# A change to a kernel

A Trainium2 kernel in raw Bass. Each change is traced through the code before it is run; then its result is given, and at the end why.

## The inputs

The reference program's inputs, by name, type and shape:

~~~text
x: float32 [32, 64, 256]
ctx_2048: float32 [32, 64, 256]
mask_BxS2_bf1: bool [32, 64]
L0_attn_wq: float32 [256, 256]
L0_attn_bq: float32 [256]
L0_attn_wk: float32 [256, 256]
L0_attn_bk: float32 [256]
L0_attn_wv: float32 [256, 256]
L0_attn_bv: float32 [256]
L0_attn_wo: float32 [256, 256]
L0_attn_bo: float32 [256]
L0_xattn_Wq: float32 [256, 256]
L0_xattn_Wk: float32 [256, 64]
L0_xattn_Wv: float32 [256, 64]
L0_xattn_Wo: float32 [256, 256]
L0_ffn_gate_w: float32 [8, 256]
L0_ffn_w_gate: float32 [8, 256, 176]
L0_ffn_w_up: float32 [8, 256, 176]
L0_ffn_w_down: float32 [8, 176, 256]
L0_ffn_shgate_w: float32 [256]
L0_ffn_shw_gate: float32 [256, 352]
L0_ffn_shw_up: float32 [256, 352]
L0_ffn_shw_down: float32 [352, 256]
~~~

## The kernel

This version passes the check below. Parts that the changes do not touch are left out, as marked.

~~~python
from contextlib import ExitStack
import numpy as np
import concourse.bass as bass
from concourse import mybir
F32 = mybir.dt.float32
U32 = mybir.dt.uint32
I32 = mybir.dt.int32
U8 = mybir.dt.uint8
BF16 = mybir.dt.bfloat16
F32R = mybir.dt.float32r
ALU = mybir.AluOpType
ACT = mybir.ActivationFunctionType
AX = mybir.AxisListType
P = 128
B, S, D = 32, 64, 256
TILES = B * S // P
KC = D // P
HEADS, DH = 16, 16
GROUPS = 4
SEQS = P // S
HALF = HEADS // 2
NE, H = 8, 176
HC = H // 2
HS = 352
HS_LAST = HS - 2 * P
ROUTE = NE + 1
SLOT_TILES = 2 * TILES + NE - 1
SPARE = SLOT_TILES * P + 2
REGION = B * S + P
ZERO_ROW = NE * REGION
# ... lines 31 to 37 stand in the diff
CHOICE_COLS = sum(CHOICE_PARTS.values())
W_GU = 0
W_DOWN = W_GU + NE * KC * 2 * H
W_SHGATE = W_DOWN + NE * 2 * D
W_SHUP = W_SHGATE + KC * HS
W_SHDOWN = W_SHUP + KC * HS
W_END = W_SHDOWN + 3 * D
FIRST_SPLIT = 1
W_PARTS = 14
WARM_UP = 7
W_PART = -(-W_END // (2 * W_PARTS)) * 2
W_ALL = W_PART * W_PARTS
STEADY = range(6, TILES - 2)
LN_EPS = 1e-5
DEN_EPS = 1e-8
BIG = float(np.finfo(np.float32).max)
def wait(eng, sem, count):
    if isinstance(count, int) and count <= 0:
        return
    eng.wait_ge(sem, count)
def has(t, ahead):
    return not isinstance(t, int) or 0 <= t + ahead < TILES
def splits(t):
    return not isinstance(t, int) or 0 <= t - FIRST_SPLIT < W_PARTS
def attention_iterations(eng, body, last, before_0, before_1):
    for t in range(-1, STEADY.start):
        if t == 0:
            before_0()
        if t == 1:
            before_1()
        body(t, t % 2)
    with eng.Fori(0, len(STEADY) // 2) as pair:
        t = STEADY.start + 2 * pair
        body(t, 0)
        body(t + 1, 1)
    for t in range(STEADY.stop, last):
        body(t, t % 2)
def spread(ap, axis, n):
    shape = list(ap.shape)
    shape[axis] = n
    return ap.broadcast_to(shape)
def build(nc, a, out):
    with ExitStack() as ctx:
        def sb(name, shape, dt=F32):
            return ctx.enter_context(nc.sbuf_tensor(name, shape, dt))
        def sem(name):
            return ctx.enter_context(nc.semaphore(name))
        ident = sb("ident", [P, P])
        neg_half = sb("neg_half", [P, 1])
        eps = sb("eps", [P, 1])
        early = sb("early", [P, 1])
        minus_one = sb("minus_one", [P, 1])
        quarter = sb("quarter", [P, 1])
        out_rows = sb("out_rows", [P, TILES])
        spare_rows = sb("spare_rows", [P, SLOT_TILES])
        rev8 = sb("rev8", [P, NE])
        not_first = [sb(f"not_first{b}", [P, NE, n + 1]) for b, (_, n) in enumerate(BATCHES)]
        iota_slot = sb("iota_slot", [P, SLOT_TILES])
        base = sb("base", [P, NE])
        base_tile = sb("base_tile", [P, NE])
        region_row = sb("region_row", [P, NE])
        ones8 = sb("ones8", [P, NE])
        before_b = sb("before_b", [P, P], BF16)
        ones_b = sb("ones_b", [P, P], BF16)
        zeros = sb("zeros", [P, ROW])
        w_hi = sb("w_hi", [P, W_ALL], F32R)
        w_lo = sb("w_lo", [P, W_ALL], F32R)
        x_all = sb("x_all", [P, TILES, D])
        st3 = sb("st3", [P, 6])
        mv3 = sb("mv3", [P, 2])
        neg_mean3 = sb("neg_mean3", [P, 1])
        ve3 = sb("ve3", [P, 1])
        rs3 = sb("rs3", [P, TILES])
        nb3 = sb("nb3", [P, TILES])
        xn3 = sb("xn3", [P, D])
        x_send = sb("x_send", [P, TILES, ROW])
        lg = sb("lg", [P, TILES, NE + 1])
        lgs = sb("lgs", [P, TILES, NE])
        pe8 = sb("pe8", [P, TILES, NE])
        psum8 = sb("psum8", [P, TILES])
        hot = sb("hot", [P, 2, TILES, NE])
        tops = sb("tops", [P, 2, TILES])
        choice1 = sb("choice1", [P, CHOICE_COLS * BATCHES[1][1]])
        count1 = sb("count1", [P, NE * (2 * BATCHES[1][1] + 1)])
        hot_b = sb("hot_b", [P, 2, TILES * NE], BF16)
        upto = [sb(f"upto{b}", [P, NE, n + 1]) for b, (_, n) in enumerate(BATCHES)]
# ... lines 124 to 233 left out
        names = """x_first x_second x_rest w_kv b_kv w_q w_cross const_in ident_in heads_in mask_in ctx_in0 ctx_in1 w_out consts_v consts_p early_exp
# ... lines 235 to 243 left out
            s_xT_mm s_xh_ready s_xl_ready s_gate_mm s_up_mm
            s_th_ready s_gg_ready s_h_ready hT_mm s_hh_ready s_hl_ready s_down_mm x3_ready
            xs_in0 xs_in1 xs_in2 xs_in3
            e_xT_mm e_xh_ready e_xl_ready gu_mm e_th_ready e_gg_ready e_h_ready e_hT_mm e_hh_ready e_hl_ready
# ... lines 248 to 250 left out
        sm = {n: sem(n) for n in names.split()}
# ... lines 252 to 261 left out
        def _(sp):
# ... lines 263 to 286 left out
            for b in range(len(BATCHES)):
# ... lines 288 to 323 left out
            sp.wait_ge(sm["sent0"], 2 * 16 * BATCHES[0][1])
# ... lines 325 to 332 left out
            sp.wait_ge(sm["sent1"], 2 * 16 * BATCHES[1][1])
# ... lines 334 to 354 left out
        def _(pool):
# ... lines 356 to 359 left out
                pool.wait_ge(mv_sem, n)
                nc.gpsimd.tensor_tensor(ve, mv, eps[:, :], ALU.add).then_inc(ve_sem, 1)
                pool.wait_ge(ve_sem, n)
                nc.gpsimd.tensor_tensor(rs, ve, neg_half[:, :], ALU.pow).then_inc(rs_sem, 1)
            def rstd1(t):
                wait(pool, sm["ln1_done"], t)
                rstd(mv1[:, 1:2], st1[:, 0:1], rs1[:, :], sm["ln1_mv"], sm["ln1_ve"], sm["ln1_rs"], t + 1)
            def rstd2(t):
                wait(pool, sm["ln2_done"], t)
                rstd(mv2[:, 1:2], st2[:, 0:1], rs2[:, :], sm["ln2_mv"], sm["ln2_ve"], sm["ln2_rs"], t + 1)
            def rstd3(t):
                wait(pool, sm["ln3_rs"], t)
                rstd(mv3[:, 1:2], ve3[:, :], rs3[:, bass.ds(t, 1)], sm["ln3_mv"], sm["ln3_ve"], sm["ln3_rs"], t + 1)
                pool.wait_ge(sm["neg_mean_ready"], t + 1)
                pool.wait_ge(sm["ln3_rs"], t + 1)
                nc.gpsimd.tensor_tensor(nb3[:, bass.ds(t, 1)], neg_mean3[:, :], rs3[:, bass.ds(t, 1)], ALU.mult).then_inc(sm["ln3_nb"], 1)
            def add_bo(t):
                pool.wait_ge(sm["ln1_done"], t + 1)
                xt = x_all[:, bass.ds(t, 1), :].rearrange("p t d -> p (t d)")
                nc.gpsimd.tensor_tensor(xt, xt, bo[:, :], ALU.add).then_inc(sm["xbo_ready"], 1)
            def score_bias(t):
                wait(pool, sm["sc_ready"], t)
                ko = spread(key_off[:, bass.ds(t, 1), :], 1, HEADS)
                nc.gpsimd.tensor_tensor(bias_t[:, :].rearrange("p (h k) -> p h k", h=HEADS),
                                        alibi[:, :].rearrange("p (h k) -> p h k", h=HEADS), ko,
                                        ALU.add).then_inc(sm["bias_ready"], 1)
            def subtract_max(t):
                pool.wait_ge(sm["smax_ready"], t + 1)
                v = sc[:, :].rearrange("p (h k) -> p h k", h=HEADS)
                nc.gpsimd.tensor_tensor(v, v, spread(smax[:, :].rearrange("p (h o) -> p h o", o=1), 2, S),
                                        ALU.subtract).then_inc(sm["sub_ready"], 1)
            def split_low(c, half):
                pool.wait_ge(sm["w_hi_ready"], c + 1)
                cols = bass.ds(c * W_PART, W_PART)
                nc.gpsimd.tensor_tensor(w_lo[:, cols], w_stage[:, half, :], w_hi[:, cols].bitcast(F32),
                                        ALU.subtract).then_inc(sm["w_lo_ready"], 1)
            def row_ids():
                pool.wait_ge(sm["const_in"], 16 * W_CONST)
                nc.gpsimd.tensor_copy(x_send[:, :, D:D + 1].rearrange("p t o -> p (t o)"), out_rows[:, :]).then_inc(sm["ids_ready"], 1)
                nc.gpsimd.memset(x_send[:, :, D + 2:D + 3], 1.0).then_inc(sm["ids_ready"], 1)
            def send(t, b):
                pool.wait_ge(sm["pos_ready"], b + 1)
                pool.wait_ge(sm["fields_ready"], b + 1)
                pool.wait_ge(sm["ids_ready"], 2)
                pool.wait_ge(sm["row_ready"], t + 1)
                for r in range(2):
                    nc.gpsimd.indirect_dma_start(
                        out=xs_d[:, :], out_offset=bass.IndirectOffsetOnAxis(ap=pos[:, t, r:r + 1], axis=0),
                        in_=x_send[:, t, :], in_offset=None).then_inc(sm[f"sent{b}"], 16)
            def body(t, q):
                if has(t, -2):
                    subtract_max(t - 2)
                if has(t, 0):
                    add_bo(t)
                if has(t, -1):
                    score_bias(t - 1)
                if has(t, -3):
                    rstd3(t - 3)
                if has(t, 0):
                    rstd2(t)
                if has(t, 2):
                    rstd1(t + 2)
                if splits(t):
                    split_low(t - FIRST_SPLIT, 1 - q)
            nc.gpsimd.memset(zeros[:, :], 0.0).then_inc(sm["zeros_ready"], 1)
            rstd1(0)
            def before_0():
                pool.wait_ge(sm["w_out"], 16 * W_OUT)
            def before_1():
                pool.wait_ge(sm["mask_in"], 16 * W_MASK)
                pool.wait_ge(sm["consts_v"], 11)
                row_ids()
            attention_iterations(pool, body, TILES, before_0, before_1)
            subtract_max(TILES - 2)
            score_bias(TILES - 1)
            rstd3(TILES - 3)
            send(0, 0)
            send(1, 0)
            subtract_max(TILES - 1)
            rstd3(TILES - 2)
# ... lines 440 to 448 stand in the diff
                alone(pool, sm["pool_passed"])
# ... lines 450 to 456 stand in the diff
                nc.gpsimd.tensor_tensor(yg[:, k, :, 0, :], yg[:, k, :, 0, :], yg[:, k, :, 1, :], ALU.add).then_inc(sm["ysum_ready"], 1)
            for k in range(PAIRS):
                sum_y(k)
        @block.tensor
        def _(pe):
            T = nc.tensor
            def transpose_x(t):
                pe.wait_ge(sm["ln1_done"], t + 1)
                wait(pe, sm["xn2T_ready"], t - 1)
                for k in range(KC):
                    mm = T.transpose(ps[:, A0, k * P:(k + 1) * P], xn1[:, k * P:(k + 1) * P], ident[:, :])
                mm.then_inc(sm["xn1T_mm"], 1)
            def project_kv(t):
                pe.wait_ge(sm["xn1T_ready"], t + 1)
                if isinstance(t, int) and t == 0:
                    pe.wait_ge(sm["w_kv"], 16 * KC)
                for k in range(KC):
                    mm = T.matmul(ps[:, A2, :], xn1T[:, k, :], wkv[:, k, :], start=(k == 0), stop=(k == KC - 1))
                mm.then_inc(sm["kv_mm"], 1)
            def project_q(t):
                if isinstance(t, int) and t == 0:
                    pe.wait_ge(sm["w_q"], 16)
                for c in range(KC):
                    for k in range(KC):
                        mm = T.matmul(ps[:, A0, (KC + c) * P:(KC + c + 1) * P], wq[:, k, c * P:(c + 1) * P], xn1T[:, k, :],
                                      start=(k == 0), stop=(k == KC - 1))
                mm.then_inc(sm["q_mm"], 1)
            def key_value(t):
                pe.wait_ge(sm["kf_ready"], t + 1)
                pe.wait_ge(sm["v_ready"], t + 1)
                wait(pe, sm["x1_ready"], t)
                alone(pe, sm["pe_passed"])
                for s in range(SEQS):
                    rows = slice(s * S, (s + 1) * S)
                    for c in range(2):
                        for j in range(4):
                            g = c * 4 + j
                            mm = T.matmul(ps[32 * j:32 * j + 32, (A2, A1)[s], c * 33:c * 33 + 33],
                                          kf[rows, g * 32:g * 32 + 32], vo[rows, g, :], start=True, stop=True)
                mm.then_inc(sm["kvs_mm"], 1)
            def query_kv(t):
                pe.wait_ge(sm["kvs_ready"], t + 1)
                pe.wait_ge(sm["qf_ready"], t + 1)
                for c in range(2):
                    for s in range(SEQS):
                        mm = T.matmul(ps[s * S:(s + 1) * S, A1, c * (P + HALF):(c + 1) * (P + HALF)],
                                      qf[:, c, s * S:(s + 1) * S], kv_bd[:, s, c, :], start=True, stop=True)
                mm.then_inc(sm["numden_mm"], 1)
            def transpose_o(t):
                pe.wait_ge(sm["o_ready"], t + 1)
                for k in range(KC):
                    mm = T.transpose(ps[:, A1, k * P:(k + 1) * P], o[:, k * P:(k + 1) * P], ident[:, :])
                mm.then_inc(sm["oT_mm"], 1)
            def project_attn(t):
                pe.wait_ge(sm["oT_ready"], t + 1)
                for k in range(KC):
                    mm = T.matmul(ps[:, A1, 0:D], oT[:, k, :], wo[:, k, :], start=(k == 0), stop=(k == KC - 1))
                mm.then_inc(sm["attn_mm"], 1)
            def transpose_x2(t):
                pe.wait_ge(sm["q1_ready"], 2 * (t + 2 if has(t, 1) else t + 1))
                pe.wait_ge(sm["ln2_done"], t + 1)
                for k in range(KC):
                    mm = T.transpose(ps[:, A0, k * P:(k + 1) * P], xn2[:, k * P:(k + 1) * P], ident[:, :])
                mm.then_inc(sm["xn2T_mm"], 1)
            def project_ctx(t, q):
                pe.wait_ge(sm[f"ctx_in{q}"], 8 * (t - q) + 16)
                wait(pe, sm["sc_ready"], t)
                for k in range(KC):
                    T.matmul(ps[:, B2, 0:P], xwk[:, k, :], ctxT[:, q, k, :], start=(k == 0), stop=(k == KC - 1))
                for s in range(SEQS):
                    for r in range(2):
                        for k in range(KC):
                            mm = T.matmul(ps[r * S:(r + 1) * S, B2, 256 + s * S:256 + (s + 1) * S],
                                          ctxT[:, q, k, s * S:(s + 1) * S], xwv[:, k, :],
                                          start=(k == 0), stop=(k == KC - 1))
                mm.then_inc(sm["ckv_mm"], 1)
            def project_q2(t):
                pe.wait_ge(sm["xn2T_ready"], t + 1)
                wait(pe, sm["xn3T_ready"], t - 2)
                for c in range(KC):
# ... lines 537 to 599 left out
            def ranks(b):
                t0, n = BATCHES[b]
                bank = RANKS[b]
                hots = slice(t0 * NE, (t0 + n) * NE)
# ... lines 604 to 684 left out
            def shared_gate_up(t, p):
                pe.wait_ge(sm["s_xl_ready"], t + 1)
                wait(pe, sm["s_h_ready"], t - 1)
                shared_half(GT + p, W_SHGATE, p, sm["s_gate_mm"])
                shared_half(UP + p, W_SHUP, p, sm["s_up_mm"])
            def drain_gate(t):
                pe.wait_ge(sm["s_xl_ready"], t + 1)
                wait(pe, sm["x3_ready"], t)
                shared_half(A1, W_SHGATE, t % 2, sm["s_gate_mm"])
# ... lines 694 to 754 left out
            for t in range(DRAIN_SHARED, EARLY_SHARED):
# ... lines 756 to 758 left out
                if t + 1 < EARLY_SHARED:
# ... lines 760 to 777 left out
            def gate_up(i, p, e):
# ... lines 779 to 783 left out
                mm.then_inc(sm["gu_mm"], 1)
# ... lines 785 to 799 left out
            pe.wait_ge(sm["s_h_ready"], EARLY_SHARED - 1)
            transpose_slots(1, 1)
            shared_down(EARLY_SHARED - 2, 0)
            transpose_sh(EARLY_SHARED - 1, 1)
            expert = {}
            for i in range(SLOT_TILES + 2):
                p = i % 2
                late = EARLY_SHARED + i - SLOT_TILES
# ... lines 808 to 816 left out
                if i == 0:
                    shared_down(EARLY_SHARED - 1, 1)
                if i == 2:
                    pe.wait_ge(sm["x3_ready"], EARLY_SHARED)
# ... lines 821 to 833 left out
            for t in range(EARLY_SHARED + 2, TILES + 2):
# ... lines 835 to 842 left out
        def _(act):
# ... lines 844 to 903 left out
            def route_exp(b):
                t0, n = BATCHES[b]
                act.wait_ge(sm["lgs_ready"], b + 1)
                A.activation(pe8[:, t0:t0 + n, :], lgs[:, t0:t0 + n, :], ACT.Exp).then_inc(sm["pe8_ready"], 1)
            def shared_gates(b):
                t0, n = BATCHES[b]
                T = slice(t0, t0 + n)
# ... lines 911 to 973 left out
            def shared_tanh(t, bank):
                act.wait_ge(sm["s_gate_mm"], t + 1)
# ... lines 976 to 982 left out
            def shared(t, first, last):
                if t < last:
                    shared_tanh(t, GT + t % 2)
                if t + 1 < last:
                    shared_x_high(t + 1, (t + 1) % 2)
                if t - 1 >= first:
                    sh_high(t - 1, (t - 1) % 2)
# ... lines 990 to 1022 left out
            for t in range(DRAIN_SHARED, EARLY_SHARED):
                shared(t, DRAIN_SHARED, EARLY_SHARED)
# ... lines 1025 to 1027 left out
            def expert_tanh(i, p):
                act.wait_ge(sm["gu_mm"], i + 1)
# ... lines 1030 to 1051 left out
            sh_high(EARLY_SHARED - 1, 1)
            for i in range(SLOT_TILES - 3):
                experts(i, i % 4, i >= 1, i >= 2, True)
            for i in range(SLOT_TILES - 3, SLOT_TILES + 2):
                late = EARLY_SHARED + i - SLOT_TILES
# ... lines 1057 to 1072 left out
            for t in range(EARLY_SHARED + 2, TILES + 1):
                shared(t, 0, TILES)
        @block.vector
        def _(v):
# ... lines 1077 to 1111 left out
            def block_diagonal(t):
                v.wait_ge(sm["kvs_mm"], t + 1)
                wait(v, sm["numden_mm"], t)
                for s in range(SEQS):
# ... lines 1116 to 1120 left out
                    last = V.tensor_tensor(kv_bd[:, s, :, P:P + HALF],
# ... lines 1122 to 1200 left out
            def tiles_of(b):
                t0, n = BATCHES[b]
                return slice(t0, t0 + n), n
            def choice(b, name):
                n, at = BATCHES[b][1], 0
# ... lines 1206 to 1236 left out
            def route_hot(b):
                t0, n = BATCHES[b]
                T, n = tiles_of(b)
                V.tensor_copy(hot_b[:, :, t0 * NE:(t0 + n) * NE], hot[:, :, T, :].rearrange("p r t e -> p r (t e)")
# ... lines 1241 to 1252 left out
            def route_rows(b):
# ... lines 1254 to 1259 left out
                start = base[:, :] if b == 0 else upto[b - 1][:, :, BATCHES[b - 1][1]:].rearrange("p e o -> p (e o)")
# ... lines 1261 to 1272 left out
            def clear_rows():
                ends = upto[1][:, :, BATCHES[1][1]:].rearrange("p e o -> p (e o)")
                V.tensor_copy(zend_i[:, :], ends[0:1, :]).then_inc(sm["ends_ready"], 1)
            def slot_counts(b):
                ends = upto[b][:, :, BATCHES[b][1]:].rearrange("p e o -> p (e o)")
# ... lines 1278 to 1384 left out
                v.wait_ge(sm["s_th_ready"], t + 1)
                V.scalar_tensor_tensor(out=s_gg[:, :], in0=s_th[:, :], scalar=1.0, in1=ps[:, gate, 0:HS],
                                       op0=ALU.add, op1=ALU.mult).then_inc(sm["s_gg_ready"], 1)
                v.wait_ge(sm["s_gg_ready"], t + 1)
                v.wait_ge(sm["s_up_mm"], t + 1)
                wait(v, sm["hT_mm"], t - 1)
                V.scalar_tensor_tensor(out=s_h[:, p, :], in0=s_gg[:, :], scalar=sg4[:, bass.ds(t, 1)], in1=ps[:, up, 0:HS],
                                       op0=ALU.mult, op1=ALU.mult).then_inc(sm["s_h_ready"], 1)
            def sh_low(t, p, bank=HT):
                v.wait_ge(sm["s_hh_ready"], t + 1)
                V.tensor_tensor(s_hl[:, p, 0:2, :].rearrange("p c t -> p (c t)"), ps[:, bank, 0:2 * P],
                                s_hh[:, p, 0:2, :].rearrange("p c t -> p (c t)").bitcast(F32), ALU.subtract)
                V.tensor_tensor(s_hl[0:HS_LAST, p, 2, :], ps[0:HS_LAST, bank, 2 * P:3 * P],
                                s_hh[0:HS_LAST, p, 2, :].bitcast(F32), ALU.subtract).then_inc(sm["s_hl_ready"], 1)
            def residual3(t, bank=DN):
                v.wait_ge(sm["s_down_mm"], t + 1)
                V.tensor_tensor(xt(t), ps[:, bank, 0:D], xt(t), ALU.add).then_inc(sm["x3_ready"], 1)
            def shared(t):
                if t < EARLY_SHARED:
                    shared_h(t, t % 2, GT + t % 2, UP + t % 2)
                if t + 1 < EARLY_SHARED:
                    shared_x_low(t + 1, (t + 1) % 2)
                if t - 1 >= DRAIN_SHARED:
                    sh_low(t - 1, (t - 1) % 2)
                if t - 2 >= DRAIN_SHARED:
                    residual3(t - 2)
            shared_x_low(0, 0)
            route_expert(0, 0)
            route_top(0, 1)
            route_expert(0, 1)
            route_hot(0)
            residual2(13)
            ln3_stats(13)
            keep_logits(12)
            negate_mean3(13)
            route_rows(0)
            scale_values(14)
            v.wait_ge(sm["sg4_ready"], 1)
            shared_h(0, 0, A1, A2)
            route_weights(0)
            sh_low(0, 0, A0)
            score_add(15)
            score_max(15)
            residual2(14)
            ln3_stats(14)
            residual3(0, A1)
            shared_x_low(1, 1)
            negate_mean3(14)
            slot_counts(0)
            keep_logits(13)
            shared_h(1, 1, A1, A2)
            full_taken()
            scale_values(15)
            sh_low(1, 1, A0)
            keep_logits(14)
            residual2(15)
            ln3_stats(15)
            negate_mean3(15)
            residual3(1, A1)
            shared_x_low(2, 0)
            slot_table(0)
            shared_h(2, 0, A1, A2)
            keep_logits(15)
            route_scores(1)
            sh_low(2, 0, A0)
            route_softmax(1)
            route_top(1, 0)
            residual3(2, A1)
            shared_x_low(3, 1)
            route_expert(1, 0)
            route_top(1, 1)
            route_expert(1, 1)
            route_hot(1)
            shared(3)
            route_weights(1)
            shared(4)
            route_rows(1)
            clear_rows()
            shared(5)
            slot_counts(1)
# ... lines 1465 to 1471 stand in the diff
                                xh[:, p, :, :].rearrange("p c t -> p (c t)").bitcast(F32), ALU.subtract).then_inc(sm["e_xl_ready"], 1)
            def gate_half(i, p):
                v.wait_ge(sm["e_th_ready"], i + 1)
                V.scalar_tensor_tensor(out=e_gg[:, p, :], in0=e_th[:, p, :], scalar=1.0, in1=ps[:, EG + p, 0:H],
                                       op0=ALU.add, op1=ALU.mult).then_inc(sm["e_gg_ready"], 1)
            def up_half(i, p):
                v.wait_ge(sm["e_gg_ready"], i + 1)
                wait(v, sm["e_hT_mm"], i - 1)
                V.scalar_tensor_tensor(out=e_h[:, p, :], in0=e_gg[:, p, :], scalar=0.5, in1=ps[:, EG + p, H:2 * H],
                                       op0=ALU.mult, op1=ALU.mult).then_inc(sm["e_h_ready"], 1)
            def h_low(i, p):
                v.wait_ge(sm["e_hh_ready"], i + 1)
                V.tensor_tensor(e_hl[:, p, :, :].rearrange("p c t -> p (c t)"), ps[0:HC, EH + p, 0:2 * P],
                                e_hh[:, p, :, :].rearrange("p c t -> p (c t)").bitcast(F32), ALU.subtract).then_inc(sm["e_hl_ready"], 1)
            def choice_of(i):
                q = i % 4
                v.wait_ge(sm[f"xs_in{q}"], 4 * (i - q) + 16)
                V.tensor_tensor(second[:, i:i + 1], xs[:, q, D + 4:D + 5], slot_rev[:, i:i + 1], ALU.not_equal
                                ).then_inc(sm["second_ready"], 1)
            def id_and_weight(i):
                q = i % 4
                v.wait_ge(sm["second_ready"], i + 1)
                V.scalar_tensor_tensor(out=id_w[:, i, :], in0=xs[:, q, D + 2:D + 4], scalar=second[:, i:i + 1], in1=xs[:, q, D:D + 2],
                                       op0=ALU.mult, op1=ALU.add).then_inc(sm["id_w_ready"], 1)
            def rows_out(i):
                v.wait_ge(sm["id_w_ready"], i + 1)
                V.tensor_tensor(out_row[:, i:i + 1], id_w[:, i, 0:1], spare_rows[:, i:i + 1], ALU.max
                                ).then_inc(sm["out_row_ready"], 1)
            def experts(i):
                p = i % 2
                gate_half(i, p)
                if i + 1 < SLOT_TILES:
                    id_and_weight(i + 1)
                up_half(i, p)
                if i + 1 < SLOT_TILES:
                    rows_out(i + 1)
                if i >= 1:
                    h_low(i - 1, 1 - p)
                if i + 2 < SLOT_TILES:
                    slots_low(i + 2, p)
                    choice_of(i + 2)
            slots_low(0, 0)
            choice_of(0)
            slots_low(1, 1)
            choice_of(1)
            residual3(EARLY_SHARED - 2)
            sh_low(EARLY_SHARED - 1, 1)
            id_and_weight(0)
            rows_out(0)
            experts(0)
            residual3(EARLY_SHARED - 1)
            for i in range(1, SLOT_TILES):
                experts(i)
            shared_x_low(EARLY_SHARED, 0)
            shared_h(EARLY_SHARED, 0, GT, UP)
            h_low(SLOT_TILES - 1, (SLOT_TILES - 1) % 2)
            shared_x_low(EARLY_SHARED + 1, 1)
            shared_h(EARLY_SHARED + 1, 1, GT + 1, UP + 1)
            shared_x_low(EARLY_SHARED + 2, 0)
            sh_low(EARLY_SHARED, 0)
            def combine(k):
                v.wait_ge(sm["ysum_ready"], k + 1)
                v.wait_ge(sm["x3_ready"], 2 * k + 2)
                V.tensor_tensor(x_all[:, 2 * k:2 * k + 2, :], yg[:, k, :, 0, :], x_all[:, 2 * k:2 * k + 2, :], ALU.add
                                ).then_inc(sm["comb_ready"], 1)
            combined = {12: 1, 13: 3, 14: 5, 15: 7, 17: 8}
            done = 0
            for t in range(EARLY_SHARED + 2, TILES + 2):
                if t < TILES:
                    shared_h(t, t % 2, GT + t % 2, UP + t % 2)
                if t + 1 < TILES:
                    shared_x_low(t + 1, (t + 1) % 2)
                if t - 1 < TILES:
                    sh_low(t - 1, (t - 1) % 2)
                residual3(t - 2)
                while done < combined.get(t, 0):
                    combine(done)
                    done += 1
def kernel(**inputs):
    import concourse.bacc as _bacc
# ... lines 1552 to 1573 left out
    arrays = {
# ... lines 1575 to 1585 left out
        **{f"not_first{b}": np.tile((np.arange(NE * (n + 1)) % (n + 1) > 0).astype(np.float32), (P, 1))
           for b, (_, n) in enumerate(BATCHES)},
# ... lines 1588 to 1610 left out
~~~

## The check

Each version is built for the chip and then run in the instruction-level simulator with its race detector on. The run must end, and the outputs must be finite and agree with the reference within bounds. A version can fail by a data race, a semaphore race, a deadlock, NaN or inf, wrong values, a read of memory that it has not written, or a refusal by the build. The simulator fills memory that was never written with NaN and refuses most reads of bytes that still belong to an earlier tile.

## Change 1, to the kernel above

~~~diff
--- before.py
+++ after.py
@@ -31,7 +31,7 @@
 ROW = D + 5
 BATCHES = ((0, 12), (12, 4))
 DRAIN_SHARED = 3
-EARLY_SHARED = 8
+EARLY_SHARED = 10
 FULL_SLOTS = (2 * BATCHES[0][1] * P - NE * (P - 1) + P - 1) // P
 PAIRS = TILES // 2
 CHOICE_PARTS = {"nmx": 1, "prec": 1, "prob": NE, "is_top": NE, "top_e": 1, "gap": 11, "sum": 1, "w_second": 1}
@@ -440,9 +440,9 @@
             send(2, 0)
             send(3, 0)
             rstd3(TILES - 1)
-            for b, (t0, n) in enumerate(BATCHES):
-                for t in range(max(t0, 4), t0 + n):
-                    send(t, b)
+            for t in range(4, BATCHES[0][1]):
+                pool.wait_ge(sm["s_gate_mm"], t - 1)
+                send(t, 0)
             def scatter_out(i, q):
                 pool.wait_ge(sm["out_row_ready"], i + 1)
                 pool.wait_ge(sm["e_y_ready"], i + 1)
@@ -450,7 +450,12 @@
                 nc.gpsimd.indirect_dma_start(
                     out=y_d[:, :], out_offset=bass.IndirectOffsetOnAxis(ap=out_row[:, i:i + 1], axis=0),
                     in_=e_y[:, q, :], in_offset=None).then_inc(sm[f"ys_out{q}"], 16)
-            for i in range(SLOT_TILES):
+            for n, t in enumerate(range(BATCHES[1][0], TILES)):
+                pool.wait_ge(sm["gu_mm"], n + 1)
+                send(t, 1)
+                if n >= 1:
+                    scatter_out(n - 1, (n - 1) % 4)
+            for i in range(BATCHES[1][1] - 1, SLOT_TILES):
                 scatter_out(i, i % 4)
             def sum_y(k):
                 pool.wait_ge(sm[f"y_in{k}"], 16)
@@ -1465,7 +1470,8 @@
             v.wait_ge(sm["sg4_ready"], 2)
             shared(6)
             slot_table(1)
-            shared(7)
+            for t in range(7, EARLY_SHARED):
+                shared(t)
             def slots_low(i, p):
                 v.wait_ge(sm["e_xh_ready"], i + 1)
                 V.tensor_tensor(xl[:, p, :, :].rearrange("p c t -> p (c t)"), ps[:, EX + p, 0:D],
~~~

### Trace

1. The diff by hunk.
   - Hunk 1: `EARLY_SHARED` goes from 8 to 10. It sets loop bounds on PE, ACT and DVE, and the late tile numbers `EARLY_SHARED + i - SLOT_TILES`.
   - Hunk 2: Pool sends of tiles 4..11 (batch 0) get a wait on `s_gate_mm` of `t - 1`; the batch 1 sends leave this loop.
   - Hunk 3: sends of tiles 12..15 wait on `gu_mm` and alternate with `scatter_out(0..2)`; the remaining scatters start at 3.
   - Hunk 4: DVE's `shared(7)` becomes `shared(7..9)`.

2. Constants. `TILES` = 16, `SLOT_TILES` = 32 + 7 = 39, and batches are 0..11 and 12..15. `FULL_SLOTS` = (3072 - 8*127 + 127)//128 = 2183//128 = 17, and does not depend on `EARLY_SHARED`. No buffer shape printed uses `EARLY_SHARED`, so space does not grow.

3. Parity. Several calls fix a half: `sh_low(EARLY_SHARED - 1, 1)`, `shared_down(EARLY_SHARED - 2, 0)`, `transpose_sh(EARLY_SHARED - 1, 1)`, `shared_x_low(EARLY_SHARED, 0)`. Do they still name the half that the loops use? Tile 9 is odd and uses 1, tile 8 is even and uses 0, tile 10 uses 0, tile 11 uses 1. 8 and 10 have the same parity, so every fixed half and `GT`/`UP` bank still matches.

4. DVE coverage of shared tiles. Before the experts, `shared_h` covers tiles 0, 1, 2 by hand, 3..6 by calls, and now 7, 8, 9. Trip 8: `shared_h(8, 0)`, `shared_x_low(9, 1)`, `sh_low(7, 1)`, `residual3(6)`. Trip 9: `shared_h(9, 1)`, no `shared_x_low` since 10 < 10 is false, `sh_low(8, 0)`, `residual3(7)`. Then come `residual3(8)`, `sh_low(9, 1)`, and `residual3(9)` after `experts(0)`. Nothing is skipped or done twice, and the counts run in order: `x3_ready` is 10 after `residual3(9)`, which meets PE's `pe.wait_ge(sm["x3_ready"], EARLY_SHARED)` at i = 2. That residual needs `shared_down(9, 1)`, which PE issues at i = 0. No cycle.

5. The tail. DVE does `shared_h` of 10 and 11, `shared_x_low` of 10, 11 and 12, and `sh_low(10)`. The loop runs t = 12..17. At t = 12: `shared_h(12)`, `shared_x_low(13)`, `sh_low(11)`, `residual3(10)`. The last trip does `residual3(15)`. PE's loop spans 12..17 and ACT's 12..16, matching. PE and ACT take 10 and 11 through `late`: i = 39 gives 10, i = 40 gives 11.

6. Does `combined = {12: 1, 13: 3, 14: 5, 15: 7, 17: 8}` ask for a tile too early now that the loop starts at 12? `combine(k)` waits for `x3_ready` of 2k + 2. After `residual3(t - 2)` the count is t - 1. At 12: k = 0 needs 2 against 11. At 14: k = 4 needs 10 against 13. At 15: k = 6 needs 14 against 14. At 17: k = 7 needs 16 against 16. All eight combine, each count already met on DVE's own earlier work.

7. Can `combine(0)`, now in the first tail trip, block what the scatters need? It waits on `ysum_ready`, hence on every slot's output. The DVE work for slot 38 is `h_low(SLOT_TILES - 1, ...)`, issued before the tail; tiles 10 and 11, which PE and ACT interleave with the last slots, have their `shared_x_low` and `shared_h` issued before it too. PE's and ACT's expert loops end before their own tail loops. `residual3(10)` precedes `combine(0)` and needs `sh_low(10)`, also issued. So experts do not wait behind the combine.

8. Batch 0 sends against `s_gate_mm`. Trips: t = 4 waits for 3, t = 7 for 6, t = 11 for 10. The semaphore rises once per shared tile: `drain_gate` for 0..2, then `shared_gate_up`; ACT's `act.wait_ge(sm["s_gate_mm"], t + 1)` agrees. Ten early tiles give exactly 10, from tile 9. With 8 early tiles the last two waits would have rested on late tiles, so hunk 1 and hunk 2 fit.

9. Could gate 10 itself depend on `sent0`? Slot loads follow `sp.wait_ge(sm["sent0"], 2 * 16 * BATCHES[0][1])`, that is 384, and need all the sends. Tile 9's gate needs `s_xl_ready` 10, given by `shared_x_low(9, 1)` in `shared(8)`, and `s_h_ready` 8. On DVE both stand before `slots_low(0, 0)`, the first slot consumer. On ACT the early loop ends before `experts(0, ...)`. On PE the gate of tile 9 falls in the trip t = 9; `transpose_slots(1, 1)` and the expert loop come after the loop. Where `transpose_slots(0, 0)` sits is in lines left out; the printed lines show no slot work before tile 9's gate. No printed cycle.

10. Batch 1 sends against `gu_mm`. n = 0, 1, 2, 3 wait for 1, 2, 3, 4, increments of `gate_up(0..3)`. Those need slots 0..3 and, by prefetch, up to about 5. Do those loads depend on `sent1`? SP waits for `sent1` of 128 only after the block that follows `sent0`; `FULL_SLOTS` = 17 full slots can come from batch 0 rows alone. The load lines there are left out, but the order sent0, loads, sent1 fits. So sends 12..15 do not gate slots 0..5.

11. The scatters between. `send(13, 1)` is followed by `scatter_out(0)`, waiting for `out_row_ready` 1 and `e_y_ready` 1; then `send(14, 1)`, `scatter_out(1)`, `send(15, 1)`, `scatter_out(2)`. Then `range(3, 39)`. Each slot scatters once, in order, with `q` = n - 1 for 0..2, equal to i % 4. Four `e_y` buffers mean slot 0's result needs no earlier scatter. `e_y_ready` 1 needs DVE's `h_low(0)` in `experts(1)`, which needs slot 3 loaded, again batch 0 work. No cycle.

12. Does a late batch 1 send race with slot loads? A send writes `xs_d` rows chosen by `pos`; loads of full slots read rows batch 0 filled, ordered by `sent0`. Slots reaching batch 1 rows load after `sent1`, whose total is still 4 * 2 * 16 = 128. The Trainium skill says the full DMA increment means data landed, and both waits ask for full totals. `pos_ready` of 2 and `row_ready` waits remain inside `send`.

13. New waits on monotone counters: `s_gate_mm` and `gu_mm` each have one producer engine in the printed lines, PE, whose matmuls the Trainium skill says complete in program order. A threshold therefore names one definite matmul, so no semaphore race arises. No new operand or engine rule is touched.

14. Weighing. The riskiest new access is the delayed send of tiles 12..15, closed by the batch 1 wait on SP at 128 and by the 17 full slots of batch 0. The other risk, a stall at `s_gate_mm` 10, is closed by tile 9's gate preceding the printed slot work. Some doubt stays on the PE and SP lines left out. The forecast is a pass.

Verdict before the run: it passes the check (chance of passing: 84 in 100).

### Result

The version passed the check. It also gave the right result on a Trainium2 chip.

## Why change 1 passed

A near version deadlocked:

~~~text
DeadlockException: Deadlock detected!
simulate(): machine quiescent with 17 timeline(s) still parked — deadlock:
  core 0 I-135: parked on SemWait { wait: SyncWait { sync_type: semaphore, id: 203, ant_name: Some("sent0"), wait_mode: sem_ge_imm, wait_value: Some(384), wait_reg: None }, receive_overhead_ns: 0 }
  core 0 I-1375: parked on SemWait { wait: SyncWait { sync_type: semaphore, id: 208, ant_name: Some("s_gate_mm"), wait_mode: sem_ge_imm, wait_value: Some(10), wait_reg: None }, receive_overhead_ns: 8 }
[cut]
~~~

From that version to this one:

~~~diff
--- before.py
+++ after.py
@@ -1471,5 +1471,6 @@
             shared(6)
             slot_table(1)
-            shared(7)
+            for t in range(7, EARLY_SHARED):
+                shared(t)
             def slots_low(i, p):
                 v.wait_ge(sm["e_xh_ready"], i + 1)
~~~

The place that could break is the last batch 0 send. With `EARLY_SHARED` = 10, `pool.wait_ge(sm["s_gate_mm"], t - 1)` at t = 11 needs 10, so tile 9's gate must run before SP's `sent0` wait of 2 * 16 * 12 = 384 can pass. That gate waits in `shared_gate_up` for `s_xl_ready` 10. The tenth increment is `shared_x_low(9, 1)`, issued by `shared(8)`. The line `for t in range(7, EARLY_SHARED):` keeps `shared(8)` and `shared(9)` ahead of `slots_low(0, 0)`.

The near version stops at `shared(7)`, whose `shared_x_low` is tile 8's, so `s_xl_ready` stays at 9. I-1375 is parked on `s_gate_mm` >= 10. The sends of tiles 0..10 give 11 * 32 = 352, and I-135 is parked on `sent0` >= 384. DVE has gone on, likely to `slots_low(0, 0)`, which needs a slot not yet loaded. The rule comes from the code: DVE runs its list in order, so the increment that a batch 0 send needs must stand before the first slot consumer. The message confirms the two waits.

The trace in hindsight. The forecast was right. Step 9 decided it, with step 4's coverage of tiles 8 and 9: it put `s_xl_ready` 10 in `shared(8)`, ahead of `slots_low(0, 0)`. One detail that DVE's printed order does not bear out, step 11: "which needs slot 3 loaded". In `experts(1)` DVE issues `h_low(0, 0)` before `slots_low(3, 1)`; its earlier slot work reaches slot 2 only, so on DVE the need is smaller; the PE and ACT expert lines are left out, and the conclusion stands. Steps 9, 10 and 12 rested on left-out PE and SP lines for the place of `transpose_slots(0, 0)` and the slot loads; step 11's four `e_y` buffers were inferred from `i % 4`. The pass settles those doubts for the simulator, and the correct chip result agrees.

To carry over. When a send is made to wait for a later tile's matmul count, find the instruction that gives that matmul's last input and check that it stands on its engine before the first wait for data the send supplies. When a tile count is raised, check that every engine's hand-written sequence covers the new tiles.
